# A change to a kernel

A Trainium2 kernel in raw Bass. Each change is traced through the code before it is run; then its result is given, and at the end why.

## The inputs

The reference program's inputs, by name, type and shape:

~~~text
L0_attn_hidden_states: float32 [2, 2048, 256]
L0_attn_Wq: float32 [256, 256]
L0_attn_bq: float32 [256]
L0_attn_Wqa: float32 [256, 16]
L0_attn_bqa: float32 [16]
L0_attn_Wk: float32 [256, 256]
L0_attn_bk: float32 [256]
L0_attn_Wka: float32 [256, 16]
L0_attn_bka: float32 [16]
L0_attn_Wt: float32 [256, 256]
L0_attn_bt: float32 [256]
L0_ffn_norm_weight: float32 [256]
L0_ffn_router_w: float32 [8, 256]
L0_ffn_sw1: float32 [256, 1024]
L0_ffn_sb1: float32 [1024]
L0_ffn_sw2: float32 [1024, 256]
L0_ffn_sb2: float32 [256]
L0_ffn_ew1: float32 [8, 256, 1024]
L0_ffn_eb1: float32 [8, 1024]
L0_ffn_ew2: float32 [8, 1024, 256]
L0_ffn_eb2: float32 [8, 256]
~~~

## The kernel

This version passes the check below. Parts that the changes do not touch are left out, as marked.

~~~python
from contextlib import ExitStack
import numpy as np
import concourse.bass as bass
from concourse import mybir
ALU = mybir.AluOpType
ACT = mybir.ActivationFunctionType
F32 = mybir.dt.float32
F32R = mybir.dt.float32r
BF16 = mybir.dt.bfloat16
I32 = mybir.dt.int32
U32 = mybir.dt.uint32
X = mybir.AxisListType.X
P = 128
D, KD = 256, 2
H, MH = 1024, 8
E = 8
NH = 16
B, S = 2, 2048
T = B * S
NT = T // P
# ... lines 21 to 34 left out
CW = 72
NP = 2 * NT
PAIRS = 8
# ... lines 38 to 65 left out
def build(nc, x, consts, attn, norm, bt, wpack, b1pack, b2pack, out):
    with ExitStack() as ctx:
        def sb(name, shape, dt=F32):
            return ctx.enter_context(nc.sbuf_tensor(name, shape, dt))
        def ps(name, shape):
            return ctx.enter_context(nc.psum_tensor(name, shape, F32))
        def sem(name):
            return ctx.enter_context(nc.semaphore(name))
        zs = nc.dram_tensor("token_in", [T, D], F32).ap()
        ys = nc.dram_tensor("token_out", [2 * T, D], F32).ap()
        x_sb = sb("x_sb", [P, NT, D])
        with ExitStack() as experts:
            w3 = experts.enter_context(nc.sbuf_tensor("w3", [P, 2, W2], F32R))
        with ExitStack() as projection:
            xlow = projection.enter_context(nc.sbuf_tensor("xlow", [P, SH, KD, 512], F32R))
        xT = sb("xT", [P, SH, KD, 512])
        cst = sb("cst", [P, C_ALL])
        nw = sb("nw", [P, KD])
        zscale = sb("zscale", [P, NT])
        dred = sb("dred", [P, B, KD])
        pq = sb("pq", [P, B, KD])
        pk = sb("pk", [P, B, KD])
        small = sb("small", [P, B, 8])
        mrow = sb("mrow", [1, B, 32])
        top = sb("top", [P, 8, NT])
        posm = sb("posm", [P, E, NT])
        sel = posm[:].rearrange("p e t -> p (e t)")[:, 0:P]
        own = posm[:].rearrange("p e t -> p (e t)")[:, P:P + 32]
        dtmp = posm[:].rearrange("p e t -> p (e t)")[:, P + 32:P + 32 + B * KD * NH].rearrange("p (b k h) -> p b k h", b=B, k=KD)
        half = posm[:].rearrange("p e t -> p (e t)")[:, P + 96:P + 104]
        cnt = sb("cnt", [P, 3, E])
        cum = sb("cum", [P, 3, E])
        ends = sb("ends", [P, 3, E])
        offs = sb("offs", [P, 3, E])
        edge = sb("edge", [P, 2, E])
        lift = sb("lift", [P, 2, E])
        half_u, whole_u, over = sb("half_u", [P, E]), sb("whole_u", [P, E]), sb("over", [P, E])
        base = sb("base", [P, 4])
        slots = sb("slots", [P, SLOTS + 2 * NBT + 4 * NCT])
        eid = sb("eid", [P, SLOTS], I32)
        pos = sb("pos", [P, 2, NT], U32)
        dst = sb("dst", [P, CW], U32)
        src = sb("src", [P, CW], U32)
        raw = sb("raw", [P, 2, W2])
        with ExitStack() as routing:
            routing.enter_context(nc.sbuf_tensor("two_slots", [P, 2, 2, W2], F32))
            unit_hot = [routing.enter_context(nc.sbuf_tensor(f"unit_hot{i}", [P, PAIRS, CW], BF16)) for i in range(2)]
            value_hot = [routing.enter_context(nc.sbuf_tensor(f"value_hot{i}", [P, PAIRS, 2, CW], BF16)) for i in range(2)]
# ... lines 114 to 121 stand in the diff
        b2s = sb("b2s", [P, D])
        with ExitStack() as routing:
            lane_hot = routing.enter_context(nc.sbuf_tensor("lane_hot", [P, 2, PAIRS, P], BF16))
        xin = sb("xin", [P, 2, 4, D])
        with ExitStack() as projection:
            projection.enter_context(nc.sbuf_tensor("mixes", [P, B, KD, D], F32))
            mhl = projection.enter_context(nc.sbuf_tensor("mhl", [P, 2, KD, D], F32R))
        fold = sb("fold", [P, 2, B, KD, D])
        gt = fold[:, 0]
        flat = fold[:].rearrange("p a b k d -> p (a b k d)")
        prob = flat[:, 0:B * 512].rearrange("p (b n) -> p b n", b=B)
        route = flat.rearrange("p (r n) -> p r n", r=8)
        pr, pr2, ra, oh1, oh2, oh = (route[:, i, :].rearrange("p (t e) -> p t e", e=E) for i in range(6))
        tot, inc = (route[:, i, :].rearrange("p (e t) -> p e t", e=E) for i in (6, 7))
        thr = route[:, 2, :].rearrange("p (e m) -> p e m", e=E)
        bcmp = flat[:, 0:(SLOTS + NBT + 2 * NCT) * E].rearrange("p (n e) -> p n e", e=E)
        late = flat[:, 4 * NT * E:]
        place = late[:, 0:2 * NP].rearrange("p (s n) -> p s n", s=2)
        part = late[:, 2 * NP:4 * NP].bitcast(U32).rearrange("p (s n) -> p s n", s=2)
        found = late[:, 4 * NP:4 * NP + 3 * CW].rearrange("p (s c) -> p s c", s=3)
        yo = flat[:, 0:4 * D].rearrange("p (r d) -> p r d", r=4)
        with ExitStack() as early:
            z_sb = early.enter_context(nc.sbuf_tensor("z_sb", [P, NT, D], F32))
            att = early.enter_context(nc.sbuf_tensor("att", [P, A_ALL], F32))
            cpair = early.enter_context(nc.sbuf_tensor("cpair", [P, B, D], F32R))
            one2 = early.enter_context(nc.sbuf_tensor("one2", [P, P], F32R))
            stats = early.enter_context(nc.sbuf_tensor("stats", [P, NT, 6], F32))
            ssum, sdif, sm2, mean, var, vare, rstd, nmr = (
                early.enter_context(nc.sbuf_tensor(name, [P, NT], F32))
                for name in ("ssum", "sdif", "sm2", "mean", "var", "vare", "rstd", "nmr"))
            gk = early.enter_context(nc.sbuf_tensor("gk", [P, KD, B, 32], F32))
            pool_sb = early.enter_context(nc.sbuf_tensor("pool_sb", [P, B, KD, NH], F32))
        xhl = sb("xhl", [P, KD, 2, 512], F32R)
        hid = sb("hid", [P, 4, 512])
        hhi = sb("hhi", [P, MH * 512], F32R)
        hlo = sb("hlo", [P, MH * 512], F32R)
        RING = 4
        ring = [xT[:, r].rearrange("p k n -> p (k n)").rearrange("p (k t d) -> p k t d", k=2, t=2) for r in range(RING)]
        psT = ps("psT", [P, 2, 512])
        psU = ps("psU", [P, 4, 512])
        psD = ps("psD", [P, 2, 512])
        ident = cst[:, C_ID:C_ID + P]
        tri = cst[:, C_TRI:C_TRI + P]
        ones = cst[:, C_ONE:C_ONE + P]
        iota = cst[:, C_IOTA:C_IOTA + NT * E].rearrange("p (t e) -> p t e", e=E)
        wq = att[:, A_WQ:A_WQ + KD * D].rearrange("p (k n) -> p k n", k=KD)
        wk = att[:, A_WK:A_WK + KD * D].rearrange("p (k n) -> p k n", k=KD)
        wt = att[:, A_WT:A_WT + KD * D].rearrange("p (k n) -> p k n", k=KD)
        wqT = att[:, A_WQT:A_WQT + KD * D].rearrange("p (k n) -> p k n", k=KD)
        wkT = att[:, A_WKT:A_WKT + KD * D].rearrange("p (k n) -> p k n", k=KD)
        wqa = att[:, A_WQA:A_WQA + KD * 32].rearrange("p (k n) -> p k n", k=KD)
        wka = att[:, A_WKA:A_WKA + KD * 32].rearrange("p (k n) -> p k n", k=KD)
        rw_in = att[:, A_RW:A_RW + KD * 32]
        rwT = posm[:].rearrange("p e t -> p (e t)")[:, 0:KD * 32].rearrange("p (k n) -> p k n", k=KD)
        hm = cst[:, C_HM:C_HM + KD * NH].rearrange("p (k h) -> p k h", k=KD)
        eye = cst[:, C_EYE:C_EYE + KD * D].rearrange("p (k n) -> p k n", k=KD)
        spare = xin[:].rearrange("p b t n -> p b (t n)")
        eT = spare[:, :, 0:512].rearrange("p b (i g h) -> p b i g h", i=4, g=4)
        pooled = spare[:, :, 512:512 + D]
        bt_bc = spare[:, 0, 768:768 + D]
        bqrep = spare[:, 1, 768:832].rearrange("p (k h) -> p k h", k=KD)
        aq = spare[:, 1, 832:896].rearrange("p (k h) -> p k h", k=KD)
        bk_ = spare[:, 1, 896:1024].rearrange("p (b k h) -> p b k h", b=B, k=KD)
        crow, chi = xin[0:2, 0, 0, 0:D], xin[0:2, 0, 1, 0:D]
        lgT = flat[:, 0:1024].rearrange("p (r n) -> p r n", r=2)
        x_rows = x.rearrange("b (p t) d -> b p t d", p=P)
        out_rows = out.rearrange("b (p t) d -> b p t d", p=P)
        def tiles_of(rows, a, z):
            b = a * B // NT
            return rows[b][:, a - b * NT // B:z - b * NT // B, :]
        zs_rows = zs.rearrange("(n p) d -> p n d", p=P)
        ys_rows = ys.rearrange("(k n p) d -> k p n d", k=2, p=P)
        lanes = cst[:, C_LANE:C_LANE + P].rearrange("p (o j) -> p o j", o=1)
# ... lines 195 to 200 stand in the diff
        x_loaded = [sem(f"x_loaded{c}") for c in range(NC)]
        cst_loaded, table_loaded, att_loaded, fold_loaded = sem("cst_loaded"), sem("table_loaded"), sem("att_loaded"), sem("fold_loaded")
        nw_loaded, bt_loaded, rw_ready = sem("nw_loaded"), sem("bt_loaded"), sem("rw_ready")
        raw_loaded = [sem("raw_loaded0"), sem("raw_loaded1")]
        b1_loaded, b2_loaded = [sem("b1_loaded0"), sem("b1_loaded1")], [sem("b2_loaded0"), sem("b2_loaded1")]
        w_hi = [sem("w1_hi"), sem("w2_hi")]
        w_lo = [sem("w1_lo"), sem("w2_lo")]
        xhi_ready, xlo_ready = sem("xhi_ready"), sem("xlo_ready")
        hhi_ready, hlo_ready, rank_read = sem("hhi_ready"), sem("hlo_ready"), sem("rank_read")
        xin_loaded = [sem("xin_loaded0"), sem("xin_loaded1")]
        z_stored = [sem(f"z_stored{i}") for i in range(4)]
        unit_hot_ready, lane_hot_ready, value_hot_ready = sem("unit_hot_ready"), sem("lane_hot_ready"), sem("value_hot_ready")
        found_ps = sem("found_ps")
# ... lines 214 to 220 stand in the diff
        xnT_ps, xnT_ready = sem("xnT_ps"), sem("xnT_ready")
        fold_ps, aq_ready = sem("fold_ps"), sem("aq_ready")
        def by_batch(name):
            return [sem(f"{name}{b}") for b in range(B)]
        score_ps, rowmax_ready, rowmaxT_ps = by_batch("score_ps"), by_batch("rowmax_ready"), by_batch("rowmaxT_ps")
        headmax_ready, max_ps, bias_ready = by_batch("headmax_ready"), by_batch("max_ps"), by_batch("bias_ready")
        prob_ready, probT_ps, probT_ready = by_batch("prob_ready"), by_batch("probT_ps"), by_batch("probT_ready")
        pooled_ps, rsum_ready, pooled_div = by_batch("pooled_ps"), by_batch("rsum_ready"), by_batch("pooled_div")
        pooledT_ps, pooled_sb, headed_ps = by_batch("pooledT_ps"), by_batch("pooled_sb"), by_batch("headed_ps")
        gk_ready, key_ps, key_ready = by_batch("gk_ready"), by_batch("key_ps"), by_batch("key_ready")
        mix_ready, m_ps, m_ready, crow_ready = by_batch("mix_ready"), by_batch("m_ps"), by_batch("m_ready"), by_batch("crow_ready")
        proj_ps, x1_ready = sem("proj_ps"), sem("x1_ready")
        xhigh_ready, xlow_ready = sem("xhigh_ready"), sem("xlow_ready")
        m_low, crow_ps = by_batch("m_low"), by_batch("crow_ps")
        var2_ready, zscale_ready = sem("var2_ready"), sem("zscale_ready")
        z_even, z_odd, zT_ps, zT_ready = sem("z_even"), sem("z_odd"), sem("zT_ps"), sem("zT_ready")
        nmr2_ready = sem("nmr2_ready")
        logits_sb, lgT_ps = sem("logits_sb"), sem("lgT_ps")
        logits_ps, el_ready, onehot_ready = sem("logits_ps"), sem("el_ready"), sem("onehot_ready")
        rank_ps, routed = sem("rank_ps"), sem("routed")
        up_ps, hid_ready, down_done, out_done = sem("up_ps"), sem("hid_ready"), sem("down_done"), sem("out_done")
        blkT_ps = sem("blkT_ps")
        combined_half = sem("combined_half")
        token_rows = [sem(f"token_rows{r}") for r in range(RING)]
        combined, out_stored = sem("combined"), sem("out_stored")
        kinds = "S" * SA + PATTERN + "S" * SZ
        NG = len(kinds)
        nrow = [ROWS[k] for k in kinds]
        steps = [4 if k == "C" else 2 * ROWS[k] for k in kinds]
        G0 = [sum(steps[:g]) for g in range(NG + 1)]
        L0 = [sum(2 * r for r in nrow[:g]) for g in range(NG + 1)]
        lows_before = [L0[g] + max(0, j - 2 if kinds[g] == "C" else j) for g in range(NG) for j in range(steps[g])]
        Q0 = [sum(nrow[:g]) for g in range(NG + 1)]
        use = [min(max(g - SA + 1, 0), SLOTS + 1) for g in range(NG)]
        nth = [kinds[:g].count(kinds[g]) for g in range(NG)]
        late_w1 = [g > 0 and kinds[g - 1] + kinds[g] == "CA" for g in range(NG)]
        slot_of = [nth[g] + {"A": 0, "B": NA, "C": NA + NBT}[kinds[g]] for g in range(SA, SA + SLOTS)]
        unit_of = [{"A": 4 * nth[g], "B": 4 * NA + 2 * nth[g], "C": 4 * NA + 2 * NBT + nth[g]}[kinds[g]]
                   for g in range(SA, SA + SLOTS)]
# ... lines 260 to 267 left out
        def _(sp):
# ... lines 269 to 294 left out
            def down_bias(u, e):
                two = b2pack[e:e + 1, :] if isinstance(e, int) else b2pack[bass.ds(e, 1), :]
                sp.dma_start(b2[:, u % 2, :], two.to_broadcast([P, D])).then_inc(b2_loaded[u % 2], 16)
# ... lines 298 to 307 left out
            def store_rows(n):
                t = 2 * n
                sp.wait_ge(combined, 2 * n + 2)
                if t >= 4 * SA:
                    sp.wait_ge(out_done, Q0[SA + SLOTS] + t - 4 * SA + 2)
# ... lines 313 to 323 left out
            for j in range(SLOTS):
# ... lines 325 to 331 left out
                sp.wait_ge(out_done, Q0[g])
# ... lines 333 to 348 left out
        def _(pool):
# ... lines 350 to 364 left out
            def scatter(j, q):
                n = Q0[SA + j] - Q0[SA] + q
                y = unit_of[j] + q
                pool.wait_ge(out_done, Q0[SA + j] + q + 1)
# ... lines 369 to 385 left out
        def _(pe):
            mm = nc.tensor.matmul
            def busy(bank, n):
                for _ in range(n):
                    mm(bank, ident, cst[:, 0:256], start=True, stop=True)
# ... lines 391 to 403 left out
            def fold_query():
                pe.wait_ge(fold_loaded, 16)
                for k in range(KD):
                    for n in range(KD):
                        mm(psD[:, 0, C_FOLD + k * P:C_FOLD + (k + 1) * P], wqT[:, n, k * P:(k + 1) * P], wide(wqa[:, n, :], 32),
                           start=(n == 0), stop=(n == KD - 1))
                for g in range(4):
                    for n in range(KD):
                        last = mm(psD[32 * g:32 * g + 32, 0, C_SB:C_SB + P], wqa[:, n, :],
                                  att[:, A_BQ + n:A_BQ + n + 1].to_broadcast([P, P]), start=(n == 0), stop=(n == KD - 1))
                last.then_inc(fold_ps, 1)
            def fold_key(b):
                pe.wait_ge(gk_ready[b], 1)
                for k in range(KD):
                    for n in range(KD):
                        mm(psD[:, b, C_FOLD + k * P:C_FOLD + (k + 1) * P], wkT[:, n, k * P:(k + 1) * P], wide(gk[:, n, b, :], 32),
                           start=(n == 0), stop=(n == KD - 1))
                for g in range(4):
                    for n in range(KD):
                        last = mm(psD[32 * g:32 * g + 32, b, C_SB:C_SB + P], gk[:, n, b, :],
                                  att[:, A_BK + n:A_BK + n + 1].to_broadcast([P, P]), start=(n == 0), stop=(n == KD - 1))
                last.then_inc(key_ps[b], 1)
            def score(b, r):
# ... lines 427 to 431 left out
                for k in range(KD):
                    for g in range(4):
                        n = 4 * b + g
                        last = mm(psU[32 * g:32 * g + 32, b, :], aq[:, k, :] if r == 0 else bk_[:, b, k, :],
                                  xT[:, n, k, :], start=(k == 0), stop=(k == KD - 1))
                last.then_inc(score_ps[b], 1)
            def turn_max(b, r):
                pe.wait_ge(rowmax_ready[b], r + 1)
                nc.tensor.transpose(psD[0:1, b, 0:P], small[:, b, 1:2], ident).then_inc(rowmaxT_ps[b], 1)
            def spread_max(b, r):
                pe.wait_ge(headmax_ready[b], r + 1)
                for g in range(4):
                    last = mm(psD[32 * g:32 * g + 32, b, C_MAX:C_MAX + P], mrow[0:1, b, :], ones[0:1, 0:P],
# ... lines 445 to 451 left out
            def pool_rows(b, r):
                pe.wait_ge(probT_ready[b], r + 1)
                for j in range(4):
                    for g in range(4):
                        mm(psD[32 * g:32 * g + 32, b, C_POOL:C_POOL + D], eT[:, b, j, g, :],
                           z_sb[:, b * (S // P) + 4 * g + j, :], start=(j == 0), stop=(j == 3))
                mm(psD[:, b, C_SUM:C_SUM + P], sel, small[:, b, 5:6].to_broadcast([P, P]), start=True, stop=True).then_inc(pooled_ps[b], 1)
            def turn_pooled(b, r):
                pe.wait_ge(pooled_div[b], r + 1)
                for k in range(KD):
                    last = nc.tensor.transpose(psD[:, b, C_POOL + k * P:C_POOL + (k + 1) * P],
                                               pooled[:, b, k * P:(k + 1) * P], ident)
                last.then_inc(pooledT_ps[b], 1)
            def project_pooled(b, r):
# ... lines 466 to 468 left out
                for n in range(KD):
                    for k in range(KD):
                        last = mm(psD[:, b, C_HEAD + n * P:C_HEAD + (n + 1) * P], wmat[:, k, n * P:(n + 1) * P],
                                  wide(pool_sb[:, b, k, :], NH), start=(k == 0), stop=(k == KD - 1))
                last.then_inc(headed_ps[b], 1)
            def mix(b):
                pe.wait_ge(mix_ready[b], 1)
                for k in range(KD):
                    for n in range(KD):
                        last = mm(psU[:, b, k * D:(k + 1) * D], wqT[:, n, k * P:(k + 1) * P], gt[:, b, n, :],
                                  start=(n == 0), stop=(n == KD - 1))
                last.then_inc(m_ps[b], 1)
                for n in range(KD):
                    last = mm(psD[0:32, b, 0:D], bqrep[:, n, :], gt[:, b, n, :], start=(n == 0), stop=(n == KD - 1))
                last.then_inc(crow_ps[b], 1)
            proj_bank = [2 * ((q + 1) % 2) if q < NT // 4 else q % 4 for q in range(NT // 2)]
            def project(q):
# ... lines 486 to 491 left out
                pair = psU[:, proj_bank[q], :].rearrange("p (t n) -> p t n", t=2)
# ... lines 493 to 495 left out
                for tt in range(2):
                    for k in range(KD):
                        mm(pair[:, tt, :], xhigh[b][:, n % 4, k, cols[tt]], mhl[:, 0, k, :], start=(tt == 0 and k == 0), stop=False)
                pe.wait_ge(xlow_ready, n + 1)
                for tt in range(2):
                    for k in range(KD):
                        mm(pair[:, tt, :], xlow[:, n, k, cols[tt]], mhl[:, 0, k, :], start=False, stop=False)
                if q % (NT // 4) == 0:
                    pe.wait_ge(m_low[b], 1)
                for tt in range(2):
                    for k in range(KD):
                        mm(pair[:, tt, :], xhigh[b][:, n % 4, k, cols[tt]], mhl[:, 1, k, :], start=False, stop=False)
                if q % (NT // 4) == 0:
                    pe.wait_ge(crow_ready[b], 1)
                last = mm(pair, one2[:, :], cpair[:, b:b + 1, :].to_broadcast([P, 2, D]), start=False, stop=True)
# ... lines 511 to 521 left out
            def router(b):
                pe.wait_ge(zT_ready, (b + 1) * NT // 4)
                pe.wait_ge(rw_ready, 1)
                for k in range(KD):
                    for g in range(4):
                        n = 4 * b + g
                        last = mm(psD[32 * g:32 * g + 32, b, :], rwT[:, k, :], xT[:, n, k, :],
                                  start=(k == 0), stop=(k == KD - 1))
                last.then_inc(logits_ps, 1)
            def ranks():
                pe.wait_ge(onehot_ready, 1)
                mm(psT[:, 1, 0:NT * E], tri_hot[:, 0, :], ones_hot[:], start=True, stop=True)
                mm(psT[:, 1, NT * E:2 * NT * E], tri_hot[:, 1, :], ones_hot[:], start=True, stop=True).then_inc(rank_ps, 1)
# ... lines 535 to 542 left out
            def find(i):
                pe.wait_ge(lane_hot_ready, i + 1)
                pe.wait_ge(value_hot_ready, i + 1)
                for n in range(PAIRS):
                    last = mm(psT[:, 0, 0:2 * CW], lane_hot[:, i % 2, n, :],
# ... lines 548 to 550 left out
            def up_rows(g):
                slot = 2 * use[g] % 4
                pe.wait_ge(w_lo[0], use[g] + 1)
                pe.wait_ge(xlo_ready, g + 1)
                for j in range(2):
                    n = G0[g] + j
                    pe.wait_ge(hid_ready, n - 3)
                    acc = psU[:, n % 4, :]
                    cols = [slice(k * H + j * 512, k * H + (j + 1) * 512) for k in range(KD)]
                    for k in range(KD):
                        mm(acc, xhl[:, k, 0, 0:P], whi[slot][:, cols[k]], start=(k == 0), stop=False)
                        mm(acc, xhl[:, k, 0, 0:P], wlo[slot][:, cols[k]], start=False, stop=False)
                    for k in range(KD):
                        last = mm(acc, xhl[:, k, 1, 0:P], whi[slot][:, cols[k]], start=False, stop=(k == KD - 1))
                    last.then_inc(up_ps, 1)
            def turn_hidden(g):
                for j in range(2):
                    n = G0[g] + 2 + j
                    pe.wait_ge(hid_ready, n - 1)
                    for i in range(4):
                        last = nc.tensor.transpose(psU[:, n % 4, i * P:(i + 1) * P], hid[:, (n - 2) % 4, i * P:(i + 1) * P], ident)
                    last.then_inc(up_ps, 1)
            def up(g, slot, groups=None):
                pe.wait_ge(xhi_ready, g + 1)
                rows, per = nrow[g] * P, 4 // nrow[g]
                for j in groups or range(2 * nrow[g]):
                    n = G0[g] + j
                    if n >= 4:
                        pe.wait_ge(hid_ready, n - 3)
                    for i in range(per):
                        acc = psU[:, n % 4, i * rows:(i + 1) * rows]
                        cols = [slice(k * H + (j * per + i) * P, k * H + (j * per + i + 1) * P) for k in range(KD)]
                        for k in range(KD):
                            mm(acc, whi[slot][:, cols[k]], xhl[:, k, 0, 0:rows], start=(k == 0), stop=False)
                        for k in range(KD):
                            mm(acc, wlo[slot][:, cols[k]], xhl[:, k, 0, 0:rows], start=False, stop=False)
                        if j == 0 and i == 0:
                            pe.wait_ge(xlo_ready, g + 1)
                        for k in range(KD):
                            last = mm(acc, whi[slot][:, cols[k]], xhl[:, k, 1, 0:rows], start=False, stop=(k == KD - 1))
                    last.then_inc(up_ps, 1)
            def down(g, slot):
# ... lines 593 to 601 stand in the diff
                    def high(c):
                        if q == 0 and c * rows % 512 == 0:
                            j = c * rows // 512
                            if high_by_dve[L0[g] + j]:
                                pe.wait_ge(hhi_ready, casts[L0[g] + j])
# ... lines 607 to 618 stand in the diff
                        high(c)
                    if q == nrow[g] - 1 and kinds[g + 1:g + 2] == "C":
                        turn_hidden(g + 1)
                    for c in range(early):
                        rest(c)
                    for c in range(first, MH):
                        high(c)
                    for c in range(early, MH):
                        last = rest(c)
                    last.then_inc(down_done, 1)
                    if g == 0 and q == 2:
                        ranks()
                    if g == FIND:
                        find(1 + q)
                    if g == FIND + 1 and q < 2:
                        find(6 + q)
            pe.wait_ge(fill_ready, 1)
            for _ in range(18):
                mm(psU[:, 3, 0:256], flat[:, 0:P], flat[:, 0:256], start=True, stop=True)
            pe.wait_ge(cst_loaded, 16)
            for q in range(4):
                turn_rows(q)
            fold_query()
            for q in range(4, 8):
                turn_rows(q)
            score(0, 0)
            busy(psU[:, 3, 0:256], 1)
            turn_max(0, 0)
            turn_rows(8)
            spread_max(0, 0)
            turn_rows(9)
            turn_rows(10)
            turn_probs(0, 0)
            turn_rows(11)
            pool_rows(0, 0)
            busy(psU[:, 3, 0:256], 1)
            turn_pooled(0, 0)
            project_pooled(0, 0)
            turn_rows(12)
# ... lines 658 to 752 left out
        def _(act):
# ... lines 754 to 769 left out
            def split_hi(h, u, slot):
                act.wait_ge(raw_loaded[h], 16 * (u + 1))
                for half in (slice(0, W2 // 2), slice(W2 // 2, W2)):
                    nc.scalar.activation(whi[slot][:, half], raw[:, h, half], copy).then_inc(w_hi[h], 1)
# ... lines 774 to 781 left out
            def pooled_out(b, r):
                act.wait_ge(rsum_ready[b], r + 1)
                nc.scalar.activation(pooled[:, b, :], psD[:, b, C_POOL:C_POOL + D], copy,
# ... lines 785 to 798 left out
            def logits_out(r):
                act.wait_ge(logits_ps, r + 1)
                nc.scalar.activation(lgT[:, r, :], psD[:, r, :], copy).then_inc(logits_sb, 1)
# ... lines 802 to 865 left out
            def evict(g, j):
# ... lines 867 to 874 left out
                for i in range(per):
                    m = (j - 2 if kinds[g] == "C" else j) * per + i
                    acc = psU[:, n % 4, i * rows:(i + 1) * rows]
                    last = nc.scalar.activation(hid[:, n % 4, i * rows:(i + 1) * rows], acc, ACT.Relu,
                                                bias=b1[:, u % 2, m:m + 1])
                    if rows == 512 and not high_by_dve[L0[g] + j]:
                        last = nc.scalar.activation(hhi[:, j * 512:(j + 1) * 512], acc, ACT.Relu,
# ... lines 882 to 948 left out
        def _(dve):
            count = [0]
            def link(ins):
                count[0] += 1
                ins.then_inc(dve_step, 1)
                dve.wait_ge(dve_step, count[0])
# ... lines 955 to 991 left out
            def folded_query():
                dve.wait_ge(fold_ps, 1)
                V.tensor_copy(aq[:], psD[:, 0, C_FOLD:C_FOLD + KD * P].rearrange("p (k h) -> p k h", k=KD)[:, :, 0:32])
                for b in range(B):
                    last = V.tensor_tensor(small[:, b, 0:1], psD[:, 0, C_SB:C_SB + 1], att[:, A_BQA:A_BQA + 1], ALU.add)
# ... lines 997 to 1007 left out
            def head_max(b, r):
                dve.wait_ge(rowmaxT_ps[b], r + 1)
                V.tensor_reduce(mrow[0:1, b, :], psD[0:1, b, 0:P].rearrange("p (g h) -> p h g", g=4), X,
                                ALU.max).then_inc(headmax_ready[b], 1)
            def softmax_bias(b, r):
# ... lines 1013 to 1017 left out
                link(V.tensor_tensor(small[:, b, 2:3], psD[:, b, C_MAX:C_MAX + 1], small[:, b, 0:1], ALU.add))
                link(V.tensor_tensor(small[:, b, 3:4], small[:, b, 0:1], small[:, b, 2:3], ALU.subtract))
                V.tensor_scalar(small[:, b, 4:5], small[:, b, 3:4], SCALE, None, ALU.mult).then_inc(bias_ready[b], 1)
            def first_lo(h, n):
                half = slice(n * W2 // 2, (n + 1) * W2 // 2)
                dve.wait_ge(w_hi[h], n + 1)
                last = V.tensor_tensor(wlo[h][:, half], raw[:, h, half], whi[h][:, half].bitcast(F32), ALU.subtract)
                if n:
                    last.then_inc(w_lo[h], 1)
            def reciprocal_sum(b, r):
                dve.wait_ge(pooled_ps[b], r + 1)
                V.reciprocal(small[:, b, 6:7], psD[:, b, C_SUM:C_SUM + 1]).then_inc(rsum_ready[b], 1)
            def add_groups(b, r):
                dve.wait_ge(pooledT_ps[b], r + 1)
                V.tensor_reduce(pool_sb[:, b], psD[:, b, C_POOL:C_POOL + D]
                                .rearrange("p (k g h) -> p k h g", k=KD, g=4)[:, :, 0:NH, :], X,
                                ALU.add).then_inc(pooled_sb[b], 1)
            def own_head(b, r):
                dve.wait_ge(headed_ps[b], r + 1)
                link(V.tensor_tensor(dtmp[:, b], psD[:, b, C_HEAD:C_HEAD + KD * P].rearrange("p (n h) -> p n h", n=KD)[:, :, 0:NH],
# ... lines 1038 to 1045 left out
            def folded_key(b):
                dve.wait_ge(key_ps[b], 1)
                V.tensor_copy(bk_[:, b], psD[:, b, C_FOLD:C_FOLD + KD * P].rearrange("p (k h) -> p k h", k=KD)[:, :, 0:32])
                V.tensor_tensor(small[:, b, 0:1], psD[:, b, C_SB:C_SB + 1], att[:, A_BKA:A_BKA + 1],
# ... lines 1050 to 1059 left out
            def bias_row(b):
                dve.wait_ge(crow_ps[b], 1)
                link(V.tensor_tensor(crow, psD[0:2, b, 0:D], bt_bc[0:2, :], ALU.add))
# ... lines 1063 to 1075 left out
            def add_rows(q):
                dve.wait_ge(proj_ps, q + 1)
                pair = x_sb[:, 2 * q:2 * q + 2, :]
                V.tensor_tensor(pair, psU[:, 2 * ((q + 1) % 2) if q < NT // 4 else q % 4, :]
                                .rearrange("p (t n) -> p t n", t=2), pair, ALU.add).then_inc(x1_ready, 1)
# ... lines 1081 to 1190 left out
            add_rows(10)
            add_rows(11)
            second_moments_of(2)
            add_rows(12)
            add_rows(13)
            z_offsets(2)
            turned_lo(0)
            add_rows(14)
            add_rows(15)
            second_moments_of(3)
            last_z_rows()
            def low(g, j):
                n = G0[g] + (j + 2 if kinds[g] == "C" else j)
                part = slice(j * 512, (j + 1) * 512)
                dve.wait_ge(hid_ready, n + 1)
                if high_by_dve[L0[g] + j]:
                    V.tensor_copy(hhi[:, part], hid[:, n % 4, :]).then_inc(hhi_ready, 1)
                    dve.wait_ge(hhi_ready, casts[L0[g] + j])
                    if kinds[g] == "C":
                        dve.wait_ge(down_done, Q0[g])
                V.tensor_tensor(hlo[:, part], hid[:, n % 4, :], hhi[:, part].bitcast(F32),
                                ALU.subtract).then_inc(hlo_ready, 1)
            def lows(g, first, end):
                for j in range(first, end):
                    low(g, j)
            def hidden(g):
                if late_w1[g]:
                    low(g, 0)
                    whole_half(use[g] + 1, 0)
                    lows(g, 1, 3)
                    whole_half(use[g] + 1, 1)
                    lows(g, 3, 8)
                else:
                    lows(g, 0, 2 * nrow[g])
            def whole_half(u, n):
                half = slice(n * W2 // 2, (n + 1) * W2 // 2)
                slot = 2 * u % 4
                dve.wait_ge(raw_loaded[0], 16 * (u + 1))
                V.tensor_copy(whi[slot][:, half], raw[:, 0, half]).then_inc(w_hi[0], 1)
# ... lines 1230 to 1242 stand in the diff
                    dve.wait_ge(b2_loaded[u % 2], 16 * (u // 2 + 1))
# ... lines 1244 to 1252 stand in the diff
                dve.wait_ge(w_hi[h], 2 * u + n + 1)
                last = V.tensor_tensor(wlo[slot][:, half], raw[:, h, half], whi[slot][:, half].bitcast(F32), ALU.subtract)
                if n:
                    last.then_inc(w_lo[h], 1)
            def finish(g):
                u = use[g] + 1
                fresh = g + 1 < NG and use[g + 1] == u
                ahead = fresh and u + 1 <= SLOTS + 1 and not late_w1[g + 1]
                if g + 1 < NG:
                    turned_lo(g + 1)
                if nrow[g] == 4:
                    if g == SA - 1:
                        half_lo(0, u, 0)
                        half_lo(0, u, 1)
                    out_rows_of(g, 0)
                    if fresh:
                        half_lo(1, u, 0)
                    out_rows_of(g, 1)
                    if fresh:
                        half_lo(1, u, 1)
                    out_rows_of(g, 2)
                    if ahead:
                        half_lo(0, u + 1, 0)
                        half_lo(0, u + 1, 1)
                    if kinds[g + 1] != "C":
                        out_rows_of(g, 3)
                    if kinds[g] == "A" and kinds[g + 1] != "C":
                        shared_bias(nth[g])
                else:
                    if kinds[g] == "C":
                        out_rows_of(g - 1, 3)
                    half_lo(1, u, 0)
                    half_lo(1, u, 1)
                    for q in range(nrow[g]):
                        out_rows_of(g, q)
                    if kinds[g] == "C":
                        shared_bias(nth[g - 1])
                    if ahead:
                        half_lo(0, u + 1, 0)
                        half_lo(0, u + 1, 1)
            def shared_bias(i):
                if i == 0:
                    dve.wait_ge(bias_loaded, 16)
                    dve.wait_ge(out_done, 4 * SA)
                for t in range(3 * i, min(NT, 3 * i + 3)):
                    V.tensor_tensor(x_sb[:, t, :], x_sb[:, t, :], b2s[:], ALU.add).then_inc(bias_added, 1)
# ... lines 1299 to 1302 left out
            def best(src, row, onehot):
                link(V.tensor_reduce(top[:, row, :], src[:], X, ALU.min))
                link(V.tensor_tensor(ra[:], src[:], over_e(top[:, row, :]), ALU.is_equal))
                link(V.scalar_tensor_tensor(line(ra), line(ra), -float(E), iota.rearrange("p t e -> p (t e)"),
                                            ALU.mult, ALU.add))
                link(V.tensor_reduce(top[:, row + 1, :], ra[:], X, ALU.min))
                link(V.tensor_scalar(top[:, row + 1, :], top[:, row + 1, :], float(E), None, ALU.add))
                link(V.tensor_tensor(onehot[:], iota, over_e(top[:, row + 1, :]), ALU.is_equal))
# ... lines 1311 to 1325 left out
            link(V.reciprocal(top[:, 0:4:2, :], top[:, 0:4:2, :]))
            link(V.tensor_tensor(top[:, 4, :], top[:, 0, :], top[:, 2, :], ALU.add))
            link(V.tensor_scalar(top[:, 4, :], top[:, 4, :], EPS_W, None, ALU.add))
            link(V.reciprocal(top[:, 5, :], top[:, 4, :]))
            V.tensor_tensor(top[:, 6, :], top[:, 0, :], top[:, 5, :], ALU.mult)
            link(V.tensor_tensor(top[:, 7, :], top[:, 2, :], top[:, 5, :], ALU.mult))
# ... lines 1332 to 1339 left out
                V.tensor_tensor(posm[:], posm[:], tot[:], ALU.add)
                link(V.tensor_tensor(thr[:], inc[:, :, NT - 1:NT].to_broadcast([P, E, MAXU]),
                                     cst[:, C_THR:C_THR + E * MAXU].rearrange("p (e m) -> p e m", e=E), ALU.is_gt))
                V.tensor_reduce(cnt[:, 0, :], thr.rearrange("p e (m r) -> p e m r", r=4)[:, :, :, 3], X, ALU.add)
                V.tensor_reduce(half_u[:], thr.rearrange("p e (m r) -> p e m r", r=2)[:, :, :, 1], X, ALU.add)
                link(V.tensor_reduce(whole_u[:], thr, X, ALU.add))
                V.scalar_tensor_tensor(cnt[:, 1, :], cnt[:, 0, :], -2.0, half_u[:], ALU.mult, ALU.add)
                link(V.scalar_tensor_tensor(cnt[:, 2, :], half_u[:], -2.0, whole_u[:], ALU.mult, ALU.add))
                link(V.tensor_tensor_scan(cum[:].rearrange("p c e -> p (c e)"), cst[:, C_CUM:C_CUM + 3 * E],
                                          cnt[:].rearrange("p c e -> p (c e)"), 0.0, ALU.mult, ALU.add))
            def places():
                link(V.tensor_scalar(ends[:, 0, :], cum[:, 0, :], 4.0 * P, None, ALU.mult))
                link(V.tensor_scalar(base[:, 0:1], ends[:, 0, E - 1:E], float(ROW_B), None, ALU.max))
                link(V.tensor_scalar(ends[:, 1, :], cum[:, 1, :], 2.0 * P, base[:, 0:1], ALU.mult, ALU.add))
                link(V.tensor_scalar(base[:, 1:2], ends[:, 1, E - 1:E], float(ROW_C), None, ALU.max))
                link(V.tensor_scalar(ends[:, 2, :], cum[:, 2, :], float(P), base[:, 1:2], ALU.mult, ALU.add))
                V.tensor_scalar(base[:, 2:3], ends[:, 1, E - 1:E], float(ROW_C - 2 * P), float(ROW_B - 2 * P - ROW_C),
                                ALU.is_gt, ALU.mult)
                V.scalar_tensor_tensor(offs[:, 0, :], cnt[:, 0, :], -4.0 * P, ends[:, 0, :], ALU.mult, ALU.add)
                V.scalar_tensor_tensor(offs[:, 1, :], cnt[:, 1, :], -2.0 * P, ends[:, 1, :], ALU.mult, ALU.add)
                link(V.scalar_tensor_tensor(offs[:, 2, :], cnt[:, 2, :], -float(P), ends[:, 2, :], ALU.mult, ALU.add))
                V.tensor_scalar(over[:], offs[:, 2, :], float(ROW_END), None, ALU.is_ge)
                link(V.tensor_scalar(base[:, 3:4], base[:, 2:3], float(ROW_C - 2 * P - ROW_END), None, ALU.add))
                link(V.scalar_tensor_tensor(offs[:, 2, :], over[:], base[:, 3:4], offs[:, 2, :], ALU.mult, ALU.add))
                link(V.tensor_scalar(edge[:, 0, :], cnt[:, 0, :], 4.0 * P, None, ALU.mult))
                link(V.scalar_tensor_tensor(edge[:, 1, :], cnt[:, 1, :], 2.0 * P, edge[:, 0, :], ALU.mult, ALU.add))
                V.tensor_tensor(lift[:, 0, :], offs[:, 1, :], edge[:, 0, :], ALU.subtract)
                link(V.tensor_tensor(lift[:, 1, :], offs[:, 2, :], edge[:, 1, :], ALU.subtract))
                link(V.tensor_tensor(lift[:, 1, :], lift[:, 1, :], lift[:, 0, :], ALU.subtract))
                link(V.tensor_tensor(lift[:, 0, :], lift[:, 0, :], offs[:, 0, :], ALU.subtract))
            def whole_positions():
                V.tensor_tensor(tot[:], posm[:], per_e(edge[:, 0, :], NT), ALU.is_ge)
                link(V.tensor_tensor(inc[:], posm[:], per_e(edge[:, 1, :], NT), ALU.is_ge))
                V.tensor_tensor(tot[:], tot[:], per_e(lift[:, 0, :], NT), ALU.mult)
                V.tensor_tensor(inc[:], inc[:], per_e(lift[:, 1, :], NT), ALU.mult)
                link(V.tensor_tensor(posm[:], posm[:], per_e(offs[:, 0, :], NT), ALU.add))
                link(V.tensor_tensor(tot[:], tot[:], inc[:], ALU.add))
                link(V.tensor_tensor(posm[:], posm[:], tot[:], ALU.add))
            def own_positions():
                for k, (onehot, prod) in enumerate(((oh1, ra), (oh2, pr2))):
                    link(V.tensor_tensor(prod[:], onehot[:], posm[:].rearrange("p e t -> p t e"), ALU.mult))
                    link(V.tensor_reduce(top[:, 4 + k, :], prod[:], X, ALU.add))
                    V.tensor_copy(pos[:, k, :], top[:, 4 + k, :])
            def experts_of_slots():
                rho = cst[:, C_RHO:C_RHO + SLOTS * E].rearrange("p (n e) -> p n e", e=E)
                first = 0
                for row, skip in ((0, 0), (1, NA), (2, NA + NBT)):
                    n = SLOTS - skip
                    last = V.tensor_tensor(bcmp[:, first:first + n, :], rho[:, skip:, :],
                                           ends[:, row:row + 1, :].to_broadcast([P, n, E]), ALU.is_ge)
                    first += n
                link(last)
                nB, nC = NBT + NCT, NCT
                four, two, one = slots[:, 0:SLOTS], slots[:, SLOTS:SLOTS + nB], slots[:, SLOTS + nB:SLOTS + nB + nC]
                more, most = slots[:, SLOTS + nB + nC:SLOTS + 2 * nB + nC], slots[:, SLOTS + 2 * nB + nC:SLOTS + 2 * nB + 2 * nC]
                link(V.tensor_reduce(slots[:, 0:first], bcmp, X, ALU.add))
                V.tensor_scalar(more, two, -float(E), None, ALU.add)
                link(V.tensor_scalar(most, one, -float(E), None, ALU.add))
                V.scalar_tensor_tensor(more, four[:, NA:], float(E), more, ALU.is_ge, ALU.mult)
                link(V.scalar_tensor_tensor(most, two[:, NBT:], float(E), most, ALU.is_ge, ALU.mult))
                link(V.tensor_tensor(four[:, NA:], four[:, NA:], more, ALU.add))
                link(V.tensor_tensor(four[:, NA + NBT:], four[:, NA + NBT:], most, ALU.add))
                link(V.tensor_scalar(four, four, float(E - 1), None, ALU.min))
                V.tensor_copy(eid[:], four).then_inc(routed, 1)
            def lane_and_unit():
                whole = pos[:].rearrange("p k t -> p (k t)")
                units, rest = part[:, 0, :], part[:, 1, :]
                V.tensor_scalar(units, whole, 7, None, ALU.logical_shift_right)
                link(V.tensor_scalar(rest, whole, P - 1, None, ALU.bitwise_and))
                V.tensor_copy(place[:, 0, :], units)
                link(V.tensor_copy(place[:, 1, :], rest))
            def hot(i):
                pair = slice(i * PAIRS, (i + 1) * PAIRS)
                unit, lane = (place[:, s, pair].rearrange("p (n o) -> p n o", o=1) for s in range(2))
                if i >= 2:
                    dve.wait_ge(found_ps, i - 1)
                V.tensor_tensor(unit_hot[i % 2][:], lanes[:, :, 0:CW].to_broadcast([P, PAIRS, CW]),
                                unit.to_broadcast([P, PAIRS, CW]), ALU.is_equal).then_inc(unit_hot_ready, 1)
                V.tensor_tensor(lane_hot[:, i % 2], lanes.to_broadcast([P, PAIRS, P]),
                                lane.to_broadcast([P, PAIRS, P]), ALU.is_equal)
                dve.wait_ge(unit_hot_ready, i + 1)
                V.tensor_tensor(value_hot[i % 2][:, :, 1, :], unit_hot[i % 2][:],
                                tiles[:, pair].to_broadcast([P, PAIRS, CW]), ALU.mult).then_inc(lane_hot_ready, 1)
            def rows_of_slots():
                dve.wait_ge(found_ps, NP // PAIRS)
                row, tile = psT[:, 0, 0:CW], psT[:, 0, CW:2 * CW]
                V.tensor_copy(found[:, 0, :], row)
                link(V.tensor_scalar(found[:, 1, :], row, 0.0, float(2 * T + 1), ALU.is_equal, ALU.mult))
# ... lines 1428 to 1468 left out
            def combine(n, summed):
# ... lines 1470 to 1472 left out
                dve.wait_ge(out_done, Q0[SA + SLOTS] + t - 4 * SA if t > max(2 * n, 4 * SA) else 4 * SA)
                for k in range(2):
                    for i in range(2):
# ... lines 1476 to 1478 left out
                        V.scalar_tensor_tensor(x_sb[:, t, :], ring[r][:, k, i, :], top[:, 6 + k, t:t + 1], x_sb[:, t, :],
# ... lines 1480 to 1518 left out
def kernel(**inputs):
# ... lines 1520 to 1533 left out
    w2 = w2.reshape(E + 1, MH, P, D).transpose(0, 2, 1, 3).reshape(E + 1, P, W2)
    arrays = {
# ... lines 1536 to 1541 left out
        "b1pack": np.concatenate([a[F + "eb1"], a[F + "sb1"][None]]).reshape(E + 1, MH, P).transpose(0, 2, 1),
# ... lines 1543 to 1553 left out
~~~

## The check

Each version is built for the chip and then run in the instruction-level simulator with its race detector on. The run must end, and the outputs must be finite and agree with the reference within bounds. A version can fail by a data race, a semaphore race, a deadlock, NaN or inf, wrong values, a read of memory that it has not written, or a refusal by the build. The simulator fills memory that was never written with NaN and refuses most reads of bytes that still belong to an earlier tile. The race detector takes semaphore waits and drains, with what follows from them, as order. Queue order serves between TensorE's matmuls and transposes, except in the row-tile case below; on another engine it does not order a compute instruction's write after an earlier compute instruction's read, whatever the distance. It also counts as data races, when nothing orders them, two engines on one PSUM bank and 32-partition quadrant, reads included; two matmuls from different row tiles of one tiling mode into one bank and quadrant; and two Pool instructions in which different Q7 cores both read or both write the same 16 partitions, the cores being counted from each operand's start partition. A wait on an engine's compute instruction covers its earlier compute instructions. Most reads of SBUF or PSUM bytes last written under another tensor's name are refused, padding included.

## Change 1, to the kernel above

~~~diff
--- before.py
+++ after.py
@@ -114,8 +114,7 @@
             ones_hot = routing.enter_context(nc.sbuf_tensor("ones_hot", [P, NT * E], BF16))
             tri_hot = routing.enter_context(nc.sbuf_tensor("tri_hot", [P, 2, P], BF16))
         w = sb("w", [P, 3, 2, W2], F32R)
-        wpair = [w[:, 0], w[:, 1], w[:, 2], w3]
-        whi, wlo = ([pair[:, i, :] for pair in wpair] for i in range(2))
+        whi, wlo = ([pair[:, i, :] for pair in (w[:, 0], w[:, 1], w[:, 2], w3)] for i in range(2))
         xhigh = [w[:, 1 + b].rearrange("p s (i k n) -> p (s i) k n", k=KD, n=512) for b in range(B)]
         b1 = sb("b1", [P, 2, MH])
         b2 = sb("b2", [P, 2, D])
@@ -195,6 +194,8 @@
         tiles = cst[:, C_TILE:C_TILE + NP].rearrange("p (n o) -> p n o", o=1)
         C_POOL, C_HEAD = 0, D
         C_FOLD, C_SB, C_SUM, C_MAX = 0, 2 * P, 2 * P, 3 * P
+        def down_bank(n):
+            return psD[:, n % 2, n // 2 % 2 * D:(n // 2 % 2 + 1) * D]
         def wide(ap, n):
             return ap.rearrange("p (o n) -> p o n", o=1).to_broadcast([ap.shape[0], P // n, n])
         first_loaded = [sem(f"first_loaded{n}") for n in range(CH)]
@@ -214,7 +215,7 @@
         y_stored = [sem(f"y_stored{r}") for r in range(4)]
         idx_ready = sem("idx_ready")
         bias_loaded = sem("bias_loaded")
-        half_added, bias_added = sem("half_added"), sem("bias_added")
+        bias_added = sem("bias_added")
         dve_step, pool_step = sem("dve_step"), sem("pool_step")
         var_ready, rstd_ready, fill_ready = sem("var_ready"), sem("rstd_ready"), sem("fill_ready")
         nmr_ready, xn_even, xn_odd = sem("nmr_ready"), sem("xn_even"), sem("xn_odd")
@@ -593,9 +594,9 @@
                 rows = nrow[g] * P
                 for q in range(nrow[g]):
                     n = Q0[g] + q
-                    if n >= 2:
-                        pe.wait_ge(out_done, n - 1)
-                    acc = psD[:, n % 2, :].rearrange("p (s n) -> p s n", s=2)
+                    if n >= 4:
+                        pe.wait_ge(out_done, n - 3)
+                    acc = down_bank(n)
                     late = kinds[g] == "S" and g > SA and q == 0
                     if q == nrow[g] - 1 and kinds[g + 1:g + 2] == "C":
                         up_rows(g + 1)
@@ -607,12 +608,13 @@
                             else:
                                 pe.wait_ge(hid_ready, G0[g] + j + 1)
                         part = slice(c * rows + q * P, c * rows + (q + 1) * P)
-                        mm(acc, hhi[:, part], wpair[slot][:, :, c * D:(c + 1) * D], start=(c == 0), stop=False)
+                        mm(acc, hhi[:, part], whi[slot][:, c * D:(c + 1) * D], start=(c == 0), stop=False)
+                        mm(acc, hhi[:, part], wlo[slot][:, c * D:(c + 1) * D], start=False, stop=False)
                     def rest(c):
                         if q == 0 and c * rows % 512 == 0:
                             pe.wait_ge(hlo_ready, L0[g] + c * rows // 512 + 1)
                         part = slice(c * rows + q * P, c * rows + (q + 1) * P)
-                        return mm(acc[:, 1, :], hlo[:, part], whi[slot][:, c * D:(c + 1) * D], start=False, stop=(c == MH - 1))
+                        return mm(acc, hlo[:, part], whi[slot][:, c * D:(c + 1) * D], start=False, stop=(c == MH - 1))
                     first = MH - 1 if late else 4 if kinds[g] == "C" else MH
                     early = MH - 2 if late else 4 if kinds[g] == "C" else 0
                     for c in range(first):
@@ -1230,13 +1232,12 @@
                 half_lo(0, u, n)
             def out_rows_of(g, q):
                 n, u = Q0[g] + q, use[g]
-                acc = psD[:, n % 2, :].rearrange("p (s n) -> p s n", s=2)
                 if kinds[g] == "S":
                     row = x_sb[:, 4 * nth[g] + q, :]
                     if g > SA:
                         dve.wait_ge(bias_added, NT)
                     dve.wait_ge(down_done, n + 1)
-                    V.tensor_tensor(row, acc[:, 0, :], row, ALU.add).then_inc(half_added, 1)
+                    V.tensor_tensor(row, down_bank(n), row, ALU.add).then_inc(out_done, 1)
                 else:
                     y = n - Q0[SA]
                     row = yo[:, y % 4, :]
@@ -1244,9 +1245,7 @@
                     dve.wait_ge(down_done, n + 1)
                     if y >= 4:
                         dve.wait_ge(y_stored[y % 4], 16 * (y // 4))
-                    V.tensor_tensor(row, acc[:, 0, :], b2[:, u % 2, :], ALU.add).then_inc(half_added, 1)
-                dve.wait_ge(half_added, n + 1)
-                V.tensor_tensor(row, acc[:, 1, :], row, ALU.add).then_inc(out_done, 1)
+                    V.tensor_tensor(row, down_bank(n), b2[:, u % 2, :], ALU.add).then_inc(out_done, 1)
             def half_lo(h, u, n):
                 half = slice(n * W2 // 2, (n + 1) * W2 // 2)
                 slot = (2 * u + h) % 4
~~~

### Trace

**Step 1. The hunks in order.**
- Hunk 1: `wpair` is dropped. `whi` and `wlo` are built from the same four pairs, `w[:, 0]`, `w[:, 1]`, `w[:, 2]` and `w3`.
- Hunk 2: new `down_bank(n)` returns 256 columns of `psD[:, n % 2, ...]`, with the half chosen by `n // 2 % 2`.
- Hunk 3: the semaphore `half_added` goes.
- Hunk 4: in `down`, the guard `n >= 2`, `out_done >= n - 1` becomes `n >= 4`, `out_done >= n - 3`. `acc` shrinks from a whole bank in two halves to one half.
- Hunk 5: in `high`, one 512-column matmul on the weight pair becomes two 256-column matmuls, `whi` then `wlo`, into one `acc`. `rest` adds into the same `acc`.
- Hunks 6 and 7: in `out_rows_of`, two VectorE adds per row become one, and it increments `out_done`.

**Step 2. Weight slices.** `whi[slot]` is `pair[:, 0, :]` and `wlo[slot]` is `pair[:, 1, :]`, each [P, W2]. The old operand `wpair[slot][:, :, c*D:(c+1)*D]` covered the same columns of both. For c = 7 the slice is 1792:2048, which `w2.reshape(E + 1, P, W2)` supplies with MH * D = 2048 columns. The same F32R bytes are read, under the same tensor names, after the same waits. All printed uses of `wpair` are replaced. Nothing is lost here.

**Step 3. The arithmetic.** Formerly half 0 held hhi·whi, and half 1 held hhi·wlo + hlo·whi; VectorE added both. Now all three products go into one region. `start=(c == 0)` is only on the first `whi` matmul, and the `wlo` one has `start=False`. Each row's `stop` is on the `rest` matmul with c = MH - 1. With `late`, `high` runs for c 0 to 6, `rest` for 0 to 5, then `high(7)`, then `rest` 6 and 7, so c = 0 still comes first and c = 7 of `rest` last. The sum is the same up to rounding.

**Step 4. Does a start flag spoil another row's sum?** Slots by hand: n = 0 is bank 0 columns 0:256; n = 1 is bank 1 columns 0:256; n = 2 is bank 0 columns 256:512; n = 3 is bank 1 columns 256:512; n = 4 is bank 0 columns 0:256 again. The Trainium skill's PSUM page says that `first_mm` clears the bits of the whole 2 KiB bank, but not its data. Rows are issued one after another in `down`, so row 0's group has ended when row 2 starts, and its finished data stay. `up_rows` and `turn_hidden`, which may run before a row's matmuls, write `psU`. The values are safe.

**Step 5. Overwriting of bytes.** Row 4 rewrites row 0's bytes after `out_done >= 1`, which is row 0's only eviction add. Row 7 needs `out_done >= 4`, so row 3 has been read. At a general n the wait covers row n - 4, the last user of those columns. By bytes, the guard is exact.

**Step 6. Is the bank also guarded, not only the columns?** Take g = 0. The pattern starts with kind "S", with four rows: `steps` gives 2 * ROWS = 8, and `ranks()` at `g == 0 and q == 2` implies at least three.
- Row 0: TensorE writes bank 0, low half. Its last matmul increments `down_done` to 1.
- VectorE: `dve.wait_ge(down_done, 1)`, then `tensor_tensor(row, down_bank(0), row, ...)` reads bank 0, low half, all 128 partitions, and increments `out_done` to 1.
- Row 1: TensorE writes bank 1. `n >= 4` is false, so there is no `out_done` wait.
- Row 2: again `n >= 4` is false. TensorE writes `down_bank(2)`, bank 0, high half, on all 128 partitions.

The VectorE read of bank 0 begins after row 0, and nothing in row 2 waits for it. Two different engines thus access one bank and the same quadrants. The disjoint columns do not help: the PSUM page reports collisions in one bank and quadrant also on disjoint columns, and the check counts such pairs as a race.

**Step 7. Could another wait give the order?** Inside `down`, the waits in `high` and `rest` stand under `q == 0`, so q = 2 has none. With kind "S" and q = 2, `turn_hidden` and `up_rows` are not reached, since they need q == nrow[g] - 1. Waits taken at q = 0 of row 0 precede row 0's last matmul, and the read needs that matmul's `down_done`, so they cannot cover the read. From row 0's end to row 2's first matmul there is no TensorE wait in the printed lines. The old guard at n = 2 was `out_done >= 1`, which gave exactly this order.

**Step 8. Middle and last trips.** For a four-row group with Q0 = 16, row n = 18 waits `out_done >= 15`, covering row 14. Row 16, in the same bank 0, may still be being read. The fault recurs in every group of four rows, up to the last. In two-row groups other waits at q = 0, such as `hlo_ready`, may help, but that rescues nothing above.

**Step 9. The evictions.** The single add has one PSUM input and one SBUF input, which is legal. In the "S" branch it works in place on `x_sb`; in the other it writes `yo` after the `y_stored` wait. `out_done` still rises once per row, so counts such as `Q0[g]` hold. No printed waiter of `half_added` is left. No deadlock appears: the TensorE wait is weaker than before.

**Step 10. Weighing.** Values, flags, operands and counts hold. The one fault is the unordered pair at n = 2: TensorE into `psD[:, 0, 256:512]` against the VectorE read of `psD[:, 0, 0:256]`. It has no ordering edge on any schedule, and it is met in the first group. The forecast is a data race in the form of a PSUM bank conflict.

Verdict before the run: it fails with a data race (chance of passing: 4 in 100).

### Result

The version failed with a data race.

~~~text
PsumBankConflict: PSUM bank conflict (core 0): PE WRITE(psD) and the earlier DVE READ(psD) both use PSUM bank 6, partitions 0-31, and nothing orders them: the earlier instruction is DVE instruction #285 and engine PE is only synchronized with DVE instructions through #284.
Prior Instruction I-9457 : DVE TensorTensor wait:S[down_done]>=1 out=[dt.float32@x_sb_set:[[8192, 128], [1, 256]]] in=[dt.float32@psD_set:[[1024, 128], [1, 256]], dt.float32@x_sb_set:[[8192, 128], [1, 256]]] op=AluOpType.add  update:S[out_done]++1
Current Instruction I-2585 :  PE Matmult out=[dt.float32@psD_set+256:[[1024, 128], [1, 256]]] in=[dt.float32r@w_set+4096:[[12288, 128], [1, 256]], dt.float32r@hhi_set+256:[[4096, 128], [1, 128]]] start_tensor_calc=True stop_tensor_calc=False tile_size=(128, 128) tile_position=(0, 0) 
~~~

## Trying a fix

Step 6 found this: I-9457 is VectorE's row 0 eviction, I-2585 TensorE's row 2 matmul at `psD_set+256`, both in bank 6, the first of `psD`. TensorE is ordered only through #284; the read is #285. The guard must cover row n - 2, as step 7 says.

~~~diff
--- before.py
+++ after.py
@@ -595,6 +595,6 @@
                 for q in range(nrow[g]):
                     n = Q0[g] + q
-                    if n >= 4:
-                        pe.wait_ge(out_done, n - 3)
+                    if n >= 2:
+                        pe.wait_ge(out_done, n - 1)
                     acc = down_bank(n)
                     late = kinds[g] == "S" and g > SA and q == 0
~~~

Row n now waits for the eviction of row n - 2, the last user of its bank, while row n - 1 uses the other bank. The combined sum, the half banks and the single eviction all stay. The count returns to one that the kernel met before, so no deadlock is expected. The remaining risk is an order that the removed `half_added` wait gave VectorE by accident, perhaps towards left-out lines. Chance of passing: 90 in 100.

The patched version failed with a data race.

~~~text
RaceCondition: Single-core race (core 0)
READ(pos) without proper synchronization with prior op WRITE(pos) which is DVE instruction #368, but this READ is only synchronized with DVE instructions through #367.
Prior Instruction I-9603 : DVE TensorCopy wait:S[dve_step]>=124 out=[dt.uint32@pos_set+32:[[64, 128], [1, 32]]] in=[dt.float32@top_set+160:[[256, 128], [1, 32]]] 
Current Instruction I-9609 : DVE TensorScalarPtr out=[dt.uint32@fold_set+1152:[[2048, 128], [1, 64]]] in=[dt.uint32@pos_set:[[64, 128], [1, 64]], 7] op0=AluOpType.logical_shift_right reverse0=False op1=AluOpType.bypass reverse1=False apply_transpose=False is_tensor_scalar_addr=False is_scalar_tensor_tensor=False is_tensor_tensor_scan=False negate_second_output=False 
~~~

### A second try, on top of the first

The bank conflict is gone; a second fault that it hid now shows. `own_positions` ends with an unlinked `V.tensor_copy(pos[:, k, :], ...)`. For k = 1 that is I-9603, VectorE instruction #368, writing `pos_set+32`. `lane_and_unit` then reads all 64 columns of `pos` in I-9609, synchronized only through #367. The copy for k = 0 is covered by the links of the next trip; the last has none. The removed `dve.wait_ge(half_added, n + 1)` likely stood between the two, in a row eviction called from left-out lines, and covered the copy. Its replacement increments `out_done` without a VectorE wait. A repair must make VectorE wait for the copy. Linking it where it is written does so at any call order; the other printed routing helpers already end in a link or a counted increment.

~~~diff
--- before.py
+++ after.py
@@ -1379,5 +1379,5 @@
                     link(V.tensor_tensor(prod[:], onehot[:], posm[:].rearrange("p e t -> p t e"), ALU.mult))
                     link(V.tensor_reduce(top[:, 4 + k, :], prod[:], X, ALU.add))
-                    V.tensor_copy(pos[:, k, :], top[:, 4 + k, :])
+                    link(V.tensor_copy(pos[:, k, :], top[:, 4 + k, :]))
             def experts_of_slots():
                 rho = cst[:, C_RHO:C_RHO + SLOTS * E].rearrange("p (n e) -> p n e", e=E)
~~~

`link` increments `dve_step` and waits for its own running count, so both copies are finished before `lane_and_unit` reads `pos`. The count adjusts itself, and the wait depends only on VectorE, so no deadlock arises from it. The restored `out_done` guard still orders older VectorE work through `down_done`. The remaining risk is another close pair in left-out lines, such as the end of `rows_of_slots`, that also leaned on `half_added`. Chance of passing: 82 in 100.

The patched version passed the check.

The run confirms both repairs together; the first try's run had already shown the bank conflict gone. The patched version was not run on a chip. The patch cures both faults. Linking the k = 0 copy adds order that later links already gave. Given up is the change's four-row reuse distance: with the guard at two rows, `down_bank`'s second half buys no overlap. That a row eviction stood between the two helpers was guessed from left-out lines; by the diffs, the dropped wait is the only VectorE wait that the first patched version lacks against the passing kernel.

## Why change 1 failed

The rule that decides the first fault, stated by the check and the PSUM page: two engines on one bank and quadrant need order, disjoint columns included. In the earlier kernel `pe.wait_ge(out_done, n - 1)` gave that order.

The second fault has another rule: on VectorE, queue order does not make a read see an earlier write. The Trainium skill's VectorE page reports stale reads on trn2 between consecutive VectorE instructions, and none once one VectorE instruction stands between. If an eviction stands between the copy and its reader here, a chip may not show this fault; the check still asks for a wait or what follows from one. A wait on an engine's compute instruction covers its earlier compute instructions, so `dve.wait_ge(half_added, n + 1)` ordered more than its own row. Dropping it uncovered the last copy into `pos`.

A chip would be exposed to the first fault too: the PSUM page measures a TensorE write overlapping a VectorE read as `PSUM_COLLISION` with wrong data read. Here row 1's 24 matmuls lie between, so a hit needs a late VectorE; not run.

The trace in hindsight. Step 6 decided the first fault, and step 7 closed the way out. Step 10's "The one fault" is false: the first try's run showed a second. Step 9 looked for waiters of `half_added`, but not for the VectorE order that its wait gave to unlinked instructions such as the `pos` copy.

One detail of step 4 is false: `turn_hidden` does not run before a row's matmuls but after that row's first `high` matmuls; it writes `psU`, so the step's conclusion stands.

Some statements rested on left-out lines, among them step 6's "`steps` gives 2 * ROWS = 8", as `ROWS` is not printed (though `4 * nth[g] + q` supports four rows), and step 8's "recurs in every group of four rows", since in the groups at `FIND` and `FIND + 1` `find` adds waits on VectorE whose place in VectorE's order is not printed. The first result settles only rows 0 and 2 of the first group; the patched version shows no later conflict under the restored guard.

To carry over. When a change packs several accumulators into one PSUM bank and relaxes the reuse wait, recount the wait by bank and quadrant, not by columns: the next TensorE write to a bank and quadrant must be ordered after the other engine's last read of any part of that bank and quadrant. When it also drops a wait of an engine on itself, look for unlinked writes before that wait whose bytes are read or written after it, and for unlinked reads before it whose bytes are written after it.
